# A change to a kernel

A Trainium2 kernel in raw Bass. Each change is traced through the code before it is run; then its result is given, and at the end why.

## The inputs

The reference program's inputs, by name, type and shape:

~~~text
x: float32 [4096, 128]
adj: float32 [4096, 4096]
L0_gnn_context: float32 [4096, 256]
L0_gnn_W_common: float32 [128, 256]
L0_gnn_w_left: float32 [128]
L0_gnn_b_left: float32 []
L0_gnn_w_right: float32 [128]
L0_gnn_b_right: float32 []
L0_ffn_Wr: float32 [128, 8]
L0_ffn_br: float32 [8]
L0_ffn_ln_g: float32 [8, 128]
L0_ffn_ln_b: float32 [8, 128]
L0_ffn_W1: float32 [8, 128, 512]
L0_ffn_b1: float32 [8, 512]
L0_ffn_W2: float32 [8, 512, 128]
L0_ffn_b2: float32 [8, 128]
~~~

## The kernel

This version passes the check below. Parts that the changes do not touch are left out, as marked.

~~~python
import concourse.bass as bass
from concourse import mybir
from contextlib import ExitStack
FP32 = mybir.dt.float32
FP32R = mybir.dt.float32r
U32 = mybir.dt.uint32
ALU = mybir.AluOpType
BF16 = mybir.dt.bfloat16
I32 = mybir.dt.int32
ACT = mybir.ActivationFunctionType
AX_X = mybir.AxisListType.X
P = 128
N = 4096
D = 128
T = N // P
KC = 256 // P
IT = 4
G = T // IT
GI = IT * P
JC = 512
C = N // JC
JB = JC // P
RING = 4
NB = N // P
E = 8
H = 512
HB = H // P
DA = D + 1
SLOPE = 0.2
EPS = 1e-5
CT = 4
PAIRS = 7
XT = 8
DEEP = 4
AHEAD = 3
POST_OWN = 26
ACT_OWN = 2
POOL_OWN = 19
PW = D + 2
TR = 2 * P
REGION = N + TR
NT = 2 * N // TR + E - 1
LAST4 = (NT - 1) // 4
PADS = E * REGION
SPARE = NT - 2 * N // TR
class Count:
    def __init__(self, engine, sem):
        self.engine, self.sem, self.base, self.n = engine, sem, 0, 0
    def __call__(self, instruction):
        instruction.then_inc(self.sem, 1)
        self.n += 1
        self.wait()
    def mark(self, instruction):
        instruction.then_inc(self.sem, 1)
        self.n += 1
    def wait(self):
        self.engine.wait_ge(self.sem, self.base + self.n)
    def enter(self, i, per_step):
        self.outside, self.per_step = self.base + self.n, per_step
        self.base, self.n = self.outside + i * per_step, 0
    def leave(self, steps):
        assert self.n == self.per_step, (self.n, self.per_step)
        self.base, self.n = self.outside + steps * self.per_step, 0
def build(nc, x, adj, context, W_common, w_left, b_left, w_right, b_right,
          Wr, br, ln_g, ln_b, W1, b1, W2, b2, out):
    ctx = ExitStack()
    with ctx:
        def sb(name, shape, dt=FP32):
            return ctx.enter_context(nc.sbuf_tensor(name, shape, dt))
        def sem(name):
            return ctx.enter_context(nc.semaphore(name))
        routed_rows = nc.dram_tensor("routed_rows", (PADS + SPARE * TR, PW), FP32, kind="Internal").ap()
        results = nc.dram_tensor("results", (2 * N + (E + SPARE) * TR, D), FP32, kind="Internal").ap()
        ring = sb("adj_ring", [P, RING, IT, JC])
        mring = sb("mask_ring", [P, RING, IT, JC], BF16)
        xt = sb("x_rows", [P, T, D])
        xh_all = sb("x_norm_aug", [P, T, DA + 1])
        xh = xh_all[:, :, 0:DA]
        beta_row = sb("beta_row", [P, GI])
        wide = sb("wide", [P, 2 * E * H])
        ctx_sb = wide[:, :].rearrange("p (t k) -> p t k", t=T)
        w1 = wide[:, 0:E * H]
        w2 = wide[:, E * H:2 * E * H]
        b1c = sb("b1_columns", [P, E * HB])
        b2_row = sb("b2_row", [P, E * D])
        tbuf = sb("t_buf", [P, DEEP, GI])
        pbuf = sb("p_buf", [P, DEEP, GI])
        gsum = sb("graph_sums", [P, IT, DA])
        ident = sb("ident", [P, P])
        identb = sb("ident_bf16", [P, P], BF16)
        ones = sb("ones", [P, P])
        onesb = sb("ones_bf16", [P, P], BF16)
        before = sb("before", [P, P], BF16)
        diag = sb("diag", [P, IT, P])
        wc_sb = sb("w_common", [P, KC * P])
        wlr = sb("w_left_right", [P, 2])
        wck = sb("w_folded", [P, KC, 2])
        wrows = sb("w_folded_rows", [P, 2, KC * P])
        junk = sb("products", [P, KC * P])
        blr = sb("b_left_right", [P, 2])
        ctxT = sb("context_T", [P, 2, IT * P])
        lr = sb("left_right", [P, 2, T])
        rmax = sb("r_max", [P, 4])
        uv = sb("u_v_minus_u", [P, 3, T])
        lR = sb("left_plus_R", [P, T])
        beta = sb("beta", [P, T])
        stats = sb("stats", [P, T, 6])
        ms = sb("mean_scratch", [P, 8, T])
        half = sb("minus_half", [P, T])
        quarter_d, inverse_d, eps = (sb(n, [P, XT]) for n in ("quarter_d", "inverse_d", "eps"))
        wr_sb = sb("w_router", [P, E])
        br_row = sb("br_row", [P, E])
        iota8 = sb("iota8", [P, E])
        post_stats = sb("post_stats", [P, 2, IT, 6])
        pm = sb("post_mean_scratch", [P, 2, 8, IT])
        y1 = sb("y1", [P, IT, D])
        yT = sb("yT", [P, GI])
        lg = sb("logits", [P, IT, E])
        top = sb("top", [P, IT, 8])
        topi = sb("topi", [P, IT, 8], U32)
        lgs = sb("logits_shifted", [P, IT, E])
        chosen = sb("chosen", [P, IT, 2, E])
        picked = sb("picked", [P, IT, 2, E])
        either = sb("either", [P, IT, E], BF16)
        place = sb("place", [P, IT, E])
        carry = sb("carry", [P, E])
        region0 = sb("region_start", [P, E])
        slotf = sb("slot_fp32", [P, IT, 2])
        slot = sb("slot", [P, IT, 2], U32)
# ... lines 130 to 132 left out
        hold = sb("hold", [P, 1])
        dest = sb("dest", [P, T, 2])
        pay = sb("payload", [P, IT, 2, PW])
        padt = sb("padding", [P, 2 * E, PW])
        gcol = sb("ln_g_col", [P, E])
        bcol = sb("ln_b_col", [P, E])
        ntile = sb("tiles_per_expert", [P, 4, E])
        ntile_i = sb("tiles_per_expert_int", [P, 2, E], I32)
        kk = sb("tile_numbers", [P, NT])
        cmp = sb("tile_past_expert", [P, 2, E, NT])
        tab = sb("tile_table", [P, 4, NT])
        table = sb("tile_table_int", [P, 2, NT], I32)
        pad_at = sb("pad_rows", [P, E], I32)
        xs = sb("tile_rows", [P, 4, 2, PW])
        dq = sb("tile_dest", [P, 4, 2], U32)
        gq = sb("tile_gate", [P, 4, 2])
        xT_hi = sb("tile_T_high", [P, 2, TR], FP32R)
        xT_lo = sb("tile_T_low", [P, 2, TR], FP32R)
        yb = sb("y_biased", [P, 2, 2, D])
        yo = sb("y_out", [P, 4, 2, D])
        w1e = sb("w1_of_tile", [P, 2, 2, H], FP32R)
        hT = sb("hidden_T", [P, 2, HB, TR])
        flat = ring[:].rearrange("p a b c -> p (a b c)")
        w1_hi = flat[:, 0:E * H]
        res = flat.rearrange("p (k t d) -> p k t d", k=2, t=T)
        ps = ctx.enter_context(nc.psum_tensor("psum", [P, 8, 512], FP32))
        SUMS, TURN, Y_T, BETA = 0, 2, 6, 7
        psH, psX, psY = 0, 4, 6
        ld_small, ld_x, ld_w = sem("ld_small"), [sem(f"ld_x{k}") for k in range(T // XT)], sem("ld_w")
        ld_ctx = [sem(f"ld_ctx{k}") for k in range(T // CT)]
        ld_bias = sem("ld_bias")
        adj_ld = [sem(f"adj_loaded{k}") for k in range(RING)]
        consts, rows_sb, dots = sem("consts_ready"), sem("folded_rows_sb"), sem("dots")
# ... lines 166 to 168 left out
        rowmax, allmax, u_ready, beta_in, beta_ok = (sem(n) for n in ("rowmax", "allmax", "u_ready", "beta_in", "beta_ok"))
        diag_ready, brow_ps = sem("diag_ready"), sem("brow_ps")
        var_ready, rstd_ready = sem("var_ready"), sem("rstd_ready")
# ... lines 172 to 182 left out
        x_stats, x_norm_ok, xh_ok = sem("x_stats"), sem("x_norm_ok"), sem("xh_ok")
        h_ps, h_gelu, spares_set, spares_out = sem("h_ps"), sem("h_gelu"), sem("spares_set"), sem("spares_out")
# ... lines 185 to 190 left out
        x_v = x.rearrange("(t p) d -> p t d", p=P)
        def steps(engine, body, own=None, per_step=0):
            for q in range(4):
                body(0, q)
            with engine.Fori(1, LAST4) as h:
                if own:
                    own.enter(h - 1, 4 * per_step)
                for q in range(4):
                    body(h, q)
                if own:
                    own.leave(LAST4 - 1)
            for q in range(NT - 4 * LAST4):
                body(LAST4, q)
        def exists(h, q):
            return not (isinstance(h, int) and not 0 <= 4 * h + q < NT)
        block = ctx.enter_context(nc.Block())
        @block.sync
        def _(sp):
            def load(g, c):
                sp.dma_start(ring[:, c % RING], adj_v[g, c]).then_inc(adj_ld[c % RING], 16)
# ... lines 211 to 213 left out
            for col, b in ((0, b_left), (1, b_right)):
                sp.dma_start(blr[:, col:col + 1], b.rearrange("(a o) -> a o", a=1).broadcast_to([P, 1])).then_inc(ld_small, 16)
            def context_in(k):
                at = slice(CT * k, CT * (k + 1))
                sp.dma_start(ctx_sb[:, at], context_v[:, at]).then_inc(ld_ctx[k], 16)
            def x_in(k):
                at = slice(XT * k, XT * (k + 1))
                sp.dma_start(xt[:, at], x_v[:, at]).then_inc(ld_x[k], 16)
            for k in (0, 3, 1, 4):
                context_in(k)
# ... lines 224 to 232 left out
            load(0, 3)
            sp.wait_ge(spares_set, 1)
            sp.dma_start(routed_rows[PADS:PADS + SPARE * TR].rearrange("(j p) w -> p j w", p=P), padt[:, 0:2 * SPARE]).then_inc(spares_out, 16)
            def loads(g, last):
                for c in range(C - RING if last else C):
                    sp.wait_ge(tested, g * C + (c + 1))
                    load(g + (1 if c >= C - RING else 0), (c + RING) % C)
            loads(0, False)
            sp.wait_ge(ctxT_ps, PAIRS)
            sp.wait_ge(dots, 1)
            sp.dma_start(w1.rearrange("p (e h) -> p e h", e=E), W1.rearrange("e d h -> d e h")).then_inc(ld_w, 16)
            sp.dma_start(w2.rearrange("p (e k d) -> p e k d", e=E, k=HB), W2.rearrange("e (k p) d -> p e k d", p=P)).then_inc(ld_w, 16)
            with sp.Fori(1, G - 1) as g:
                loads(g, False)
            loads(G - 1, True)
            sp.wait_ge(pads_known, 1)
            for e in range(E):
                at = sp.value_load(pad_at[0:1, e:e + 1], min_val=e * REGION, max_val=e * REGION + N)
                sp.dma_start(routed_rows[bass.ds(at, TR)].rearrange("(a p) w -> p a w", p=P), padt[:, 2 * e:2 * e + 2]).then_inc(pads_out, 16)
            sp.wait_ge(pads_out, 16 * E)
            sp.wait_ge(table_ok, 1)
            sp.wait_ge(scattered, 16 * 2 * T)
            def rows_in(h, q):
                if not (isinstance(h, int) and h == 0):
                    sp.wait_ge(row_info, 4 * h + (q - 3))
                at = sp.value_load(table[0:1, 1, bass.ds(4 * h + q, 1)], min_val=0, max_val=PADS + (SPARE - 1) * TR)
                sp.dma_start(xs[:, q], routed_rows[bass.ds(at, TR)].rearrange("(a p) w -> p a w", p=P)).then_inc(xs_ld[q], 16)
            steps(sp, rows_in)
            for q in range(4):
                sp.wait_ge(sent[q], 32 * ((NT - q + 3) // 4))
            for k in range(4):
                for o in range(2):
                    sp.dma_start(res[:, o, 8 * k:8 * k + 8],
                                 results[o * N + k * 8 * P:o * N + (k + 1) * 8 * P].rearrange("(t p) d -> p t d", p=P)).then_inc(res_ld[k], 16)
            for k in range(4):
                sp.wait_ge(summed, k + 1)
                sp.dma_start(out_v[:, 8 * k:8 * k + 8], res[:, 0, 8 * k:8 * k + 8]).then_inc(stored, 16)
            sp.wait_ge(stored, 16 * 4)
        @block.gpsimd
        def _(pool):
            own = Count(pool, pool_own)
            for c, (s, n) in enumerate(((masked, DEEP), (p_free, DEEP), (turned, DEEP * JB), (sums_free, 2))):
                nc.gpsimd.memset(held[:, c + 1:c + 2], 0.0).then_inc(s, n)
            nc.gpsimd.memset(ones[:], 1.0).then_inc(pool_own, 1)
            own.n += 1
            own.mark(nc.gpsimd.memset(onesb[:], 1.0))
            for t, value in ((quarter_d, D / 4.0), (inverse_d, 1.0 / D), (eps, EPS)):
                own.mark(nc.gpsimd.memset(t[:], value))
            own(nc.gpsimd.memset(padt[:], 0.0))
            for dst, src, op in ((ident, ones, ALU.is_equal), (identb, onesb, ALU.is_equal)):
                nc.gpsimd.affine_select(out=dst[:], in_=src[:], compare_op=op, fill=0.0, base=0,
                                        pattern=[[-1, P]], channel_multiplier=1).then_inc(consts, 1)
            nc.gpsimd.memset(half[:], -0.5).then_inc(consts, 1)
            nc.gpsimd.affine_select(out=before[:], in_=onesb[:], compare_op=ALU.is_gt, fill=0.0, base=0,
                                    pattern=[[1, P]], channel_multiplier=-1).then_inc(consts, 1)
            nc.gpsimd.memset(xh[:, :, D:DA], 1.0).then_inc(consts, 1)
            for t, pattern, base, mult in ((iota8[:], [[1, E]], 0, 0), (region0[:], [[REGION, E]], 0, 0), (carry[:], [[REGION, E]], 0, 0),
                                           (kk[:], [[1, NT]], 0, 0)):
                nc.gpsimd.iota(t, pattern=pattern, base=base, channel_multiplier=mult,
                               allow_small_or_imprecise_dtypes=True).then_inc(consts, 1)
            nc.gpsimd.iota(dest[:], pattern=[[P, T], [N, 2]], base=0, channel_multiplier=1,
                           allow_small_or_imprecise_dtypes=True).then_inc(consts, 1)
            nc.gpsimd.iota(padt[:, :, D], pattern=[[P, 2 * E]], base=2 * N + TR * E, channel_multiplier=1,
                           allow_small_or_imprecise_dtypes=True).then_inc(spares_set, 1)
            def moments(v, m, n, ready, k):
                own.mark(nc.gpsimd.tensor_tensor(m[0], v[1], v[4], ALU.add))
                own(nc.gpsimd.tensor_tensor(m[1], v[1], v[4], ALU.subtract))
                own.mark(nc.gpsimd.tensor_tensor(m[2], v[2], v[5], ALU.add))
                own(nc.gpsimd.tensor_tensor(m[3], m[1], m[1], ALU.mult))
                own.mark(nc.gpsimd.tensor_tensor(m[5], m[0], half[:, 0:n], ALU.mult))
                own(nc.gpsimd.tensor_tensor(m[4], m[3], quarter_d[:, 0:n], ALU.mult))
                own(nc.gpsimd.tensor_tensor(m[3], m[4], m[2], ALU.add))
                own(nc.gpsimd.tensor_tensor(m[4], m[3], inverse_d[:, 0:n], ALU.mult))
                own(nc.gpsimd.tensor_tensor(m[3], m[4], eps[:, 0:n], ALU.add))
                nc.gpsimd.tensor_tensor(m[6], m[3], half[:, 0:n], ALU.pow).then_inc(ready, 1)
                pool.wait_ge(ready, k + 1)
                nc.gpsimd.tensor_tensor(m[7], m[5], m[6], ALU.mult).then_inc(ready, 1)
            def x_moments(k):
                pool.wait_ge(x_stats, k + 1)
                at = slice(XT * k, XT * (k + 1))
                moments([stats[:, at, n] for n in range(6)], [ms[:, n, at] for n in range(8)], XT, x_norm_ok, 2 * k - 2)
            pool.wait_ge(consts, 3)
            pool.wait_ge(var_ready, 1)
            nc.gpsimd.tensor_tensor(ms[:, 5, 0:XT], ms[:, 4, 0:XT], half[:, 0:XT], ALU.pow).then_inc(rstd_ready, 1)
            pool.wait_ge(rowmax, 1)
            nc.gpsimd.partition_all_reduce(rmax[:, 1:2], rmax[:, 0:1], P, bass.bass_isa.ReduceOp.max).then_inc(allmax, 1)
            def diagonal(g):
                nc.gpsimd.tensor_tensor(diag[:], ident[:].unsqueeze(1).broadcast_to([P, IT, P]),
                                        beta[:, bass.ds(IT * g, IT)].unsqueeze(2).broadcast_to([P, IT, P]), ALU.mult).then_inc(diag_ready, 1)
            pool.wait_ge(beta_ok, 1)
            diagonal(0)
            pool.dma_start(wr_sb[:], Wr).then_inc(ld_bias, 16)
            with nc.allow_non_contiguous_dma(reason="1024 elements each"):
                pool.dma_start(gcol[:], ln_g.rearrange("e d -> d e")).then_inc(ld_bias, 16)
                pool.dma_start(bcol[:], ln_b.rearrange("e d -> d e")).then_inc(ld_bias, 16)
            pool.dma_start(br_row[:], br.rearrange("(a e) -> a e", a=1).broadcast_to([P, E])).then_inc(ld_bias, 16)
            pool.dma_start(b2_row[:], b2.rearrange("(a e) d -> a (e d)", a=1).broadcast_to([P, E * D])).then_inc(ld_bias, 16)
            with nc.allow_non_contiguous_dma(reason="4096 elements"):
                pool.dma_start(b1c[:].rearrange("p (e j) -> p e j", e=E), b1.rearrange("e (j p) -> p e j", p=P)).then_inc(ld_bias, 16)
            for k in range(1, T // XT):
                x_moments(k)
            def carry_wait(done):
                pool.wait_ge(pool_held, done + 1)
                nc.gpsimd.tensor_tensor(held[:, 0:1], held[:, 0:1], held[:, 0:1], ALU.mult).then_inc(pool_held, 1)
            nc.gpsimd.memset(held[:, 0:1], 0.0).then_inc(pool_held, 1)
            def next_diagonal(g):
                pool.wait_ge(brow_ps, g + 1)
                diagonal(g + 1)
            def post_moments(g, k):
                pool.wait_ge(stats_ok, 2 * g + (k + 1))
                moments([post_stats[:, k, :, n] for n in range(6)], [pm[:, k, n] for n in range(8)], IT, norm_ok, 4 * g + 2 * k)
            def scatter(g, i):
                for k in range(2):
                    pool.indirect_dma_start(out=routed_rows, out_offset=bass.IndirectOffsetOnAxis(ap=slot[:, i, k:k + 1], axis=0),
                                            in_=pay[:, i, k], in_offset=None).then_inc(scattered, 16)
            def add_to_x(g):
                pool.wait_ge(relu_ok, g + 1)
                nc.gpsimd.tensor_tensor(xt[:, bass.ds(IT * g, IT)], xt[:, bass.ds(IT * g, IT)], y1[:], ALU.add).then_inc(x_new, 1)
            def destinations(g):
                own(nc.gpsimd.tensor_copy(pay[:, :, :, D], dest[:, bass.ds(IT * g, IT)]))
                pool.wait_ge(xn_ready, g + 1)
                pool.wait_ge(slot_ok, g + 1)
                carry_wait(g)
            def post(g, rows_before=True, diagonal_too=True):
                add_to_x(g)
                post_moments(g, 0)
                if diagonal_too:
                    next_diagonal(g + 1)
                if rows_before:
                    pool.wait_ge(scattered, 16 * 2 * IT * g)
                post_moments(g, 1)
                destinations(g)
                for i in range(IT):
                    scatter(g, i)
            def last_power(k):
                pool.wait_ge(last_var, k + 1)
                nc.gpsimd.tensor_tensor(pm[:, k, 6], pm[:, k, 3], half[:, 0:IT], ALU.pow).then_inc(norm_ok, 2)
            next_diagonal(0)
            pool.wait_ge(spares_out, 16)
            nc.gpsimd.iota(padt[:, :, D], pattern=[[P, 2 * E]], base=2 * N, channel_multiplier=1,
                           allow_small_or_imprecise_dtypes=True).then_inc(consts, 1)
            post(0, rows_before=False)
            with pool.Fori(1, G - 2) as g:
                own.enter(g - 1, POOL_OWN)
                post(g)
                own.leave(G - 3)
            add_to_x(G - 2)
            post_moments(G - 2, 0)
            pool.wait_ge(scattered, 16 * 2 * IT * (G - 2))
            post_moments(G - 2, 1)
            destinations(G - 2)
            scatter(G - 2, 0)
            scatter(G - 2, 1)
            scatter(G - 2, 2)
            last_power(0)
            scatter(G - 2, 3)
            pool.wait_ge(scattered, 16 * 2 * IT * (G - 1))
            last_power(1)
            destinations(G - 1)
            for i in range(IT):
                scatter(G - 1, i)
            def send(h, q):
                pool.wait_ge(y_gated, 4 * h + (q + 1))
                carry_wait(4 * h + (q + G))
                for a in range(2):
                    pool.indirect_dma_start(out=results, out_offset=bass.IndirectOffsetOnAxis(ap=dq[:, q, a:a + 1], axis=0),
                                            in_=yo[:, q, a], in_offset=None).then_inc(sent[q], 16)
            steps(pool, send)
        @block.scalar
        def _(act):
            own = Count(act, act_own)
            act.wait_ge(folded, 2)
            nc.scalar.activation(wrows[:].rearrange("p o k -> p (o k)"), ps[:, 4], ACT.Copy).then_inc(rows_sb, 1)
            for n in range(PAIRS):
                act.wait_ge(ctxT_ps, n + 1)
                if n >= 2:
                    act.wait_ge(ctxT_used, n - 1)
                nc.scalar.activation(ctxT[:, n % 2], ps[:, 5 + n % 2], ACT.Copy).then_inc(ctxT_sb, 1)
            act.wait_ge(allmax, 2)
            nc.scalar.activation(uv[:, 0], lr[:, 1], ACT.Exp, bias=rmax[:, 2:3]).then_inc(u_ready, 1)
            nc.scalar.activation(uv[:, 1], lr[:, 1], ACT.Exp, bias=rmax[:, 3:4], scale=SLOPE).then_inc(u_ready, 1)
            act.wait_ge(beta_in, 1)
            nc.scalar.activation(beta[:], lR[:], ACT.Exp, scale=SLOPE - 1.0).then_inc(beta_ok, 1)
            act.wait_ge(u_ready, 3)
            def save_sums(g):
                for k, (s, n) in enumerate(((first_sums, g + 1), (p_free, g * NB + (NB + DEEP)))):
                    act.wait_ge(s, n)
                    nc.scalar.activation(gsum[:, 2 * k:2 * k + 2].rearrange("p b d -> p (b d)"),
                                         ps[:, SUMS + k, 0:2 * DA], ACT.Copy).then_inc(sums_free, 1)
            def post_relu(g):
                act.wait_ge(rden_ok, g + 1)
                for i in range(IT):
                    last = nc.scalar.activation(y1[:, i], gsum[:, i, 0:D], ACT.Relu, scale=rden[:, i:i + 1])
                last.then_inc(relu_ok, 1)
            def post_norm(g, last=False):
                if last:
                    act.wait_ge(last_bias, 1)
                else:
                    act.wait_ge(norm_ok, 4 * g + 2)
                for i in range(IT):
                    last = nc.scalar.activation(y1[:, i], xt[:, bass.ds(IT * g + i, 1)].rearrange("p a d -> p (a d)"), ACT.Identity,
                                                scale=pm[:, 0, 6, i:i + 1], bias=pm[:, 0, 7, i:i + 1])
                last.then_inc(y_ready, 1)
            def post_T(g):
                act.wait_ge(yT_ps, g + 1)
                nc.scalar.activation(yT[:], ps[:, Y_T], ACT.Copy).then_inc(yT_sb, 1)
            def post_tokens(g, last=False):
                if last:
                    act.wait_ge(last_bias, 2)
                else:
                    act.wait_ge(norm_ok, 4 * g + 4)
                for i in range(IT):
                    last = nc.scalar.activation(pay[:, i, 0, 0:D], y1[:, i], ACT.Identity,
                                                scale=pm[:, 1, 6, i:i + 1], bias=pm[:, 1, 7, i:i + 1])
                own(last)
                nc.scalar.activation(pay[:, :, 1, 0:D], pay[:, :, 0, 0:D], ACT.Copy).then_inc(xn_ready, 1)
            def post_exp(g):
                act.wait_ge(lg_in, g + 1)
                nc.scalar.activation(lg[:], lgs[:], ACT.Exp).then_inc(lg_exp, 1)
            services = {2: save_sums, 7: post_relu, 17: post_norm, 21: post_T, 25: post_tokens, 27: post_exp}
            LN_NORMAL = {b + n: 8 * k + 2 * n for k, b in ((1, 6), (2, 13), (3, 21)) for n in range(4)}
            def normal_x(t):
                if t % XT == 0:
                    act.wait_ge(x_norm_ok, 2 * (t // XT))
                for t in (t, t + 1):
                    nc.scalar.activation(xh[:, t, 0:D], xt[:, t], ACT.Identity, scale=ms[:, 6, t:t + 1], bias=ms[:, 7, t:t + 1]).then_inc(xh_ok, 1)
            def scale_w1(e):
                act.wait_ge(lnb_ps, e + 1)
                at = slice(e * H, (e + 1) * H)
                nc.scalar.activation(w1[:, at], w1[:, at], ACT.Copy, scale=gcol[:, e:e + 1]).then_inc(w1_scaled, 1)
            def high_w1(e):
                act.wait_ge(tested, (G - 1) * C + (C - RING + e * H // (IT * JC) + 1))
                act.wait_ge(w1_scaled, e + 1)
                at = slice(e * H, (e + 1) * H)
                nc.scalar.activation(w1_hi[:, at].bitcast(FP32R), w1[:, at], ACT.Copy).then_inc(w1_high, 1)
            def group(g, before_it, last=False):
                act.wait_ge(brow_ps, g + 1)
# ... lines 470 to 496 left out
            def turn_out(h, q):
                if not (isinstance(h, int) and 4 * h + q < 2):
                    act.wait_ge(h_ps, 4 * h + (q - 1))
                act.wait_ge(x_turned, 4 * h + (q + 1))
                nc.scalar.activation(xT_hi[:, q % 2], ps[:, psX + q % 2, 0:TR], ACT.Copy).then_inc(xT_sb, 1)
            def gelu(h, q):
                e = act.value_load(table[0:1, 0, bass.ds(4 * h + q, 1)], min_val=0, max_val=E - 1)
                if not (isinstance(h, int) and 4 * h + q < 2):
                    act.wait_ge(y_ps, 4 * h + (q - 1))
                act.wait_ge(h_ps, 4 * h + (q + 1))
                for j in range(HB):
                    last = nc.scalar.activation(hT[:, q % 2, j], ps[:, psH + 2 * (q % 2) + j // 2, (j % 2) * TR:(j % 2 + 1) * TR],
                                                ACT.Gelu, bias=b1c[:, bass.ds(e * HB + j, 1)])
                last.then_inc(h_gelu, 1)
            act.wait_ge(bias_ready, 1)
# ... lines 512 to 514 left out
            def step(h, q):
                gelu(h, q)
                if exists(h, q + 2):
                    turn_out(h + (q + 2) // 4, (q + 2) % 4)
            steps(act, step)
        @block.vector
        def _(dve):
            own = Count(dve, dve_own)
            def centre(a, n):
                v = [stats[:, a:a + n, k] for k in range(6)]
                m = [ms[:, k, a:a + n] for k in range(6)]
                own.mark(nc.vector.tensor_tensor(m[0], v[1], v[4], ALU.add))
                own.mark(nc.vector.tensor_tensor(m[1], v[1], v[4], ALU.subtract))
                own(nc.vector.tensor_tensor(m[2], v[2], v[5], ALU.add))
                own.mark(nc.vector.tensor_scalar(m[3], m[0], 0.5, None, ALU.mult))
                own(nc.vector.tensor_tensor(m[5], m[1], m[1], ALU.mult))
                own(nc.vector.scalar_tensor_tensor(m[0], m[5], D / 4.0, m[2], ALU.mult, ALU.add))
                nc.vector.tensor_scalar(m[4], m[0], 1.0 / D, EPS, ALU.mult, ALU.add).then_inc(var_ready, 1)
            dve.wait_ge(folded, 1)
            nc.vector.tensor_copy(wck[:].rearrange("p k o -> p (k o)"), ps[:, 1, 0:2 * KC]).then_inc(folded_sb, 1)
            def stats_of(t):
                dve.wait_ge(ld_x[t // XT], 16)
                for t in range(t, t + XT // 2):
                    own.mark(nc.vector.bn_stats(stats[:, t], xt[:, t]))
                if (t + 1) % XT == 0:
                    own.wait()
                    nc.vector.memset(hold[:], 0.0).then_inc(x_stats, 1)
            def first_normal():
                dve.wait_ge(rstd_ready, 1)
                for t in range(XT):
                    own.mark(nc.vector.tensor_scalar(xh[:, t, 0:D], xt[:, t], ms[:, 3, t:t + 1], ms[:, 5, t:t + 1],
                                                     ALU.subtract, ALU.mult))
                own.wait()
            def test(g, c, k):
                if k == 0:
                    dve.wait_ge(adj_ld[c % RING], 16 * (g * (C // RING) + (c // RING + 1)))
                    dve.wait_ge(turned, g * NB + (c + 1) * JB)
                at = slice(k * IT // 2, (k + 1) * IT // 2)
                ins = nc.vector.tensor_scalar(mring[:, c % RING, at], ring[:, c % RING, at], 0.0, None, ALU.is_gt)
                if k == 1:
                    ins.then_inc(tested, 1)
            dve.wait_ge(rows_sb, 1)
            for t in range(2 * PAIRS, T):
                if t == 20:
                    stats_of(0)
                    stats_of(XT // 2)
                    centre(0, XT)
                if t % CT == 0 or t == 2 * PAIRS:
                    dve.wait_ge(ld_ctx[t // CT], 16)
                for o in range(2):
                    own(nc.vector.scalar_tensor_tensor(junk[:], ctx_sb[:, t], 1.0, wrows[:, o], ALU.mult, ALU.mult,
                                                       accum_out=lr[:, o, t:t + 1]))
            nc.vector.memset(hold[:], 0.0).then_inc(dots, 1)
            test(0, 0, 0)
            test(0, 0, 1)
            dve.wait_ge(ctxT_used, PAIRS)
            dve.wait_ge(ld_small, 5 * 16)
            for o in (1, 0):
                own.mark(nc.vector.tensor_scalar(lr[:, o, 2 * PAIRS:T], lr[:, o, 2 * PAIRS:T], blr[:, o:o + 1], None, ALU.add))
                own.mark(nc.vector.tensor_scalar(lr[:, o, 0:2 * PAIRS],
                                                 ps[:, 0, 0:4 * PAIRS].rearrange("p (t o) -> p o t", o=2)[:, o],
                                                 blr[:, o:o + 1], None, ALU.add))
            own.wait()
            nc.vector.tensor_reduce(rmax[:, 0:1], lr[:, 1], AX_X, ALU.max).then_inc(rowmax, 1)
            dve.wait_ge(allmax, 1)
            own.mark(nc.vector.tensor_scalar(rmax[:, 2:3], rmax[:, 1:2], -1.0, None, ALU.mult))
            nc.vector.tensor_scalar(rmax[:, 3:4], rmax[:, 1:2], -SLOPE, None, ALU.mult).then_inc(allmax, 1)
            nc.vector.tensor_scalar(lR[:], lr[:, 0], rmax[:, 1:2], 0.0, ALU.add, ALU.max).then_inc(beta_in, 1)
            dve.wait_ge(u_ready, 1)
            nc.vector.tensor_scalar(uv[:, 2], uv[:, 0], -1.0, None, ALU.mult).then_inc(u_ready, 1)
            first_normal()
            test(0, 1, 0)
            test(0, 1, 1)
            def post_sums(g):
                dve.wait_ge(sums_free, 2 * g + 4)
                nc.vector.reciprocal(rden[:], gsum[:, :, D]).then_inc(rden_ok, 1)
            def post_stats_of(g, k, i):
                if i == 0:
                    dve.wait_ge(y_ready if k else x_new, g + 1)
                    nc.vector.memset(hold[:], 0.0)
                for n in (i, i + 1):
                    ins = nc.vector.bn_stats(post_stats[:, k, n], y1[:, n] if k else xt[:, IT * g + n])
                    own.mark(ins)
                if i == 2:
                    own.wait()
                    nc.vector.memset(hold[:], 0.0).then_inc(stats_ok, 1)
            def post_logits(g):
                dve.wait_ge(lg_ps, g + 1)
                own.mark(nc.vector.tensor_tensor(lg[:], ps[:, Y_T, 0:IT * E].rearrange("p (i e) -> p i e", i=IT),
                                                 br_row[:].unsqueeze(1).broadcast_to([P, IT, E]), ALU.add))
            def post_logits_max(g):
                own.wait()
                own(nc.vector.tensor_reduce(rtop[:], lg[:], AX_X, ALU.max))
                nc.vector.tensor_tensor(lgs[:], lg[:], rtop[:].unsqueeze(2).broadcast_to([P, IT, E]), ALU.subtract).then_inc(lg_in, 1)
            def post_top(g):
                dve.wait_ge(lg_exp, g + 1)
                nc.vector.memset(hold[:], 0.0)
                for i in range(IT):
                    own.mark(nc.vector.max(top[:, i], lg[:, i]))
            def post_which(g):
                own.wait()
                nc.vector.memset(hold[:], 0.0)
                for i in range(IT):
                    own.mark(nc.vector.max_index(topi[:, i], top[:, i], lg[:, i]))
                own.mark(nc.vector.tensor_tensor(rtop[:], top[:, :, 0], top[:, :, 1], ALU.add))
            def post_chosen(g):
                dve.wait_ge(norm_ok, 4 * g + 3)
                own.wait()
                own.mark(nc.vector.reciprocal(rtop[:], rtop[:]))
                own(nc.vector.tensor_tensor(chosen[:], iota8[:].unsqueeze(1).unsqueeze(1).broadcast_to([P, IT, 2, E]),
                                            topi[:, :, 0:2].unsqueeze(3).broadcast_to([P, IT, 2, E]), ALU.is_equal))
                nc.vector.tensor_tensor(either[:], chosen[:, :, 0], chosen[:, :, 1], ALU.add).then_inc(either_ok, 1)
                own.mark(nc.vector.tensor_tensor(pay[:, :, :, D + 1], top[:, :, 0:2],
                                                 rtop[:].unsqueeze(2).broadcast_to([P, IT, 2]), ALU.mult))
            def post_slots(g):
                dve.wait_ge(rank_ps, g + 1)
                own(nc.vector.tensor_tensor(place[:], ps[:, Y_T, 64:64 + IT * E].rearrange("p (i e) -> p i e", i=IT),
                                            carry[:].unsqueeze(1).broadcast_to([P, IT, E]), ALU.add))
                own.mark(nc.vector.tensor_tensor(carry[:], carry[:], ps[:, Y_T, 64 + IT * E:64 + IT * E + E], ALU.add))
                own.mark(nc.vector.tensor_tensor(picked[:], chosen[:], place[:].unsqueeze(2).broadcast_to([P, IT, 2, E]), ALU.mult))
            def post_slots_out(g):
                own.wait()
                own(nc.vector.tensor_reduce(slotf[:], picked[:], AX_X, ALU.add))
                nc.vector.tensor_copy(slot[:], slotf[:]).then_inc(slot_ok, 1)
            def low_w1(e):
                at = slice(e * H, (e + 1) * H)
                dve.wait_ge(w1_high, e + 1)
                nc.vector.tensor_tensor(w1[:, at].bitcast(FP32R), w1[:, at], w1_hi[:, at], ALU.subtract).then_inc(w1_split, 1)
            def post_x(g):
                dve.wait_ge(relu_ok, g + 1)
                rows = slice(IT * g, IT * (g + 1))
                nc.vector.tensor_tensor(xt[:, rows], xt[:, rows], y1[:], ALU.add).then_inc(x_new, 1)
            def post_moments(g, k):
# ... lines 648 to 656 left out
                own(nc.vector.scalar_tensor_tensor(m[4], m[3], D / 4.0, m[2], ALU.mult, ALU.add))
                nc.vector.tensor_scalar(m[3], m[4], 1.0 / D, EPS, ALU.mult, ALU.add).then_inc(last_var, 1)
                dve.wait_ge(norm_ok, 4 * g + (2 * k + 1))
                nc.vector.tensor_tensor(m[7], m[5], m[6], ALU.mult).then_inc(last_bias, 1)
            services = {3: post_sums,
                        8: lambda g: post_stats_of(g, 0, 0), 9: lambda g: post_stats_of(g, 0, 2),
# ... lines 663 to 665 left out
            LN_STATS = {0: 8, 1: 12, 6: 16, 7: 20, 14: 24, 15: 28}
            def group(g, first, last):
                for b in range(NB):
# ... lines 669 to 679 left out
                    nc.vector.scalar_tensor_tensor(pbuf[:, b % DEEP], tbuf[:, b % DEEP], uv[:, 0, b:b + 1],
                                                   ps[:, TURN + b % DEEP].bitcast(BF16)[:, 0:GI],
                                                   ALU.add, ALU.mult).then_inc(masked, 1)
            group(0, True, False)
            dve.wait_ge(ld_bias, 6 * 16)
            dve.wait_ge(consts, 10)
            with dve.Fori(1, G - 1) as g:
                own.enter(g - 1, POST_OWN)
# ... lines 688 to 691 left out
            dve.wait_ge(lnb_ps, E)
            nc.vector.tensor_tensor(b1c[:], b1c[:], ps[:, BETA, 0:E * HB], ALU.add).then_inc(bias_ready, 1)
            post_x(G - 1)
            for k in range(2):
                post_moments(G - 1, k)
                low_w1(k)
            for b in sorted(services):
                if b >= 22:
                    services[b](G - 1)
            own.wait()
            nc.vector.tensor_copy(pad_at[:], carry[:]).then_inc(pads_known, 1)
            own(nc.vector.tensor_tensor(ntile[:, 0], carry[:], region0[:], ALU.subtract))
            own(nc.vector.tensor_scalar(ntile_i[:, 0], ntile[:, 0], float(TR - 1), None, ALU.add))
# ... lines 705 to 714 left out
            for k in range(2):
                own.mark(nc.vector.tensor_reduce(tab[:, k], cmp[:, k].rearrange("p e n -> p n e"), AX_X, ALU.add))
            own.wait()
            own.mark(nc.vector.scalar_tensor_tensor(tab[:, 2], kk[:], float(TR), tab[:, 1], ALU.mult, ALU.add))
            own(nc.vector.tensor_scalar(table[:, 0], tab[:, 0], float(E - 1), None, ALU.min))
# ... lines 720 to 722 left out
            def fetch_w1(h, q):
                e = dve.value_load(table[0:1, 0, bass.ds(4 * h + q, 1)], min_val=0, max_val=E - 1)
                if not (isinstance(h, int) and 4 * h + q < 2):
                    dve.wait_ge(h_ps, 4 * h + (q - 1))
                nc.vector.tensor_copy(w1e[:, q % 2, 0], w1_hi[:, bass.ds(e * H, H)])
                nc.vector.tensor_copy(w1e[:, q % 2, 1], w1[:, bass.ds(e * H, H)]).then_inc(w1_there, 1)
            def low_part(h, q):
                dve.wait_ge(xT_sb, 4 * h + (q + 1))
                nc.vector.tensor_tensor(xT_lo[:, q % 2], ps[:, psX + q % 2, 0:TR], xT_hi[:, q % 2].bitcast(FP32), ALU.subtract).then_inc(x_low, 1)
            def info(h, q):
                if not (isinstance(h, int) and h == 0):
                    dve.wait_ge(sent[q], 32 * h)
                dve.wait_ge(xs_ld[q], 16 * h + 16)
                nc.vector.tensor_copy(dq[:, q], xs[:, q, :, D])
                nc.vector.tensor_copy(gq[:, q], xs[:, q, :, D + 1]).then_inc(row_info, 1)
            def out_y(h, q):
                e = dve.value_load(table[0:1, 0, bass.ds(4 * h + q, 1)], min_val=0, max_val=E - 1)
                dve.wait_ge(row_info, 4 * h + (q + 1))
                dve.wait_ge(y_ps, 4 * h + (q + 1))
                own(nc.vector.tensor_tensor(yb[:, q % 2], ps[:, psY + q % 2, 0:2 * D].rearrange("p (a d) -> p a d", a=2),
                                            b2_row[:, bass.ds(e * D, D)].unsqueeze(1).broadcast_to([P, 2, D]), ALU.add))
                nc.vector.tensor_tensor(yo[:, q], yb[:, q % 2], gq[:, q].unsqueeze(2).broadcast_to([P, 2, D]), ALU.mult).then_inc(y_gated, 1)
            dve.wait_ge(w1_split, E)
            for q in range(2):
                fetch_w1(0, q)
                low_part(0, q)
            def step(h, q):
                info(h, q)
                if exists(h, q - 1):
                    out_y(h - (1 if q == 0 else 0), (q - 1) % 4)
                if exists(h, q + 2):
                    fetch_w1(h + (q + 2) // 4, (q + 2) % 4)
                    low_part(h + (q + 2) // 4, (q + 2) % 4)
            steps(dve, step, own, 1)
            out_y(LAST4, NT - 4 * LAST4 - 1)
            for k in range(4):
                at = slice(8 * k, 8 * k + 8)
                dve.wait_ge(res_ld[k], 32)
                own(nc.vector.tensor_tensor(res[:, 0, at], res[:, 0, at], res[:, 1, at], ALU.add))
                nc.vector.tensor_tensor(res[:, 0, at], res[:, 0, at], xt[:, at], ALU.add).then_inc(summed, 1)
        @block.tensor
        def _(pe):
# ... lines 765 to 772 left out
            pe.wait_ge(folded_sb, 1)
            pe.wait_ge(consts, 2)
            def context_dot(n):
                pe.wait_ge(ctxT_sb, n + 1)
                for i in range(2):
                    for k in range(KC):
                        last = nc.tensor.matmul(ps[:, 0, 2 * (2 * n + i):2 * (2 * n + i) + 2],
                                                ctxT[:, n % 2, (2 * i + k) * P:(2 * i + k + 1) * P], wck[:, k],
                                                start=(k == 0), stop=(k == KC - 1))
                last.then_inc(ctxT_used, 1)
# ... lines 783 to 795 left out
            def beta_rows(g):
                pe.wait_ge(diag_ready, g + 1)
                nc.tensor.matmul(ps[:, BETA], ones[:], diag[:].rearrange("p a b -> p (a b)"), start=True, stop=True).then_inc(brow_ps, 1)
            def turn(g, b):
                c = b // JB
                if b % JB == 0:
                    pe.wait_ge(tested, g * C + (c + 1))
                pe.wait_ge(masked, g * NB + (b + 1))
                for i in range(IT):
                    last = nc.tensor.transpose(ps[:, TURN + b % DEEP].bitcast(BF16)[:, i * P:(i + 1) * P],
                                               mring[:, c % RING, i, (b % JB) * P:(b % JB + 1) * P], identb[:])
                last.then_inc(turned, 1)
            def add_up(g, b, first):
                pe.wait_ge(masked, g * NB + (b + 1 + DEEP))
                if first and b >= XT:
                    pe.wait_ge(xh_ok, b - XT + 1)
                for i in range(IT):
                    if b == 0 and i % 2 == 0:
# ... lines 814 to 820 left out
            def post_T(g):
                pe.wait_ge(y_ready, g + 1)
                for i in range(IT):
                    last = nc.tensor.transpose(ps[:, Y_T, i * P:(i + 1) * P], y1[:, i], ident[:])
                last.then_inc(yT_ps, 1)
            def post_logits(g):
                pe.wait_ge(yT_sb, g + 1)
                for i in range(IT):
                    last = nc.tensor.matmul(ps[:, Y_T, i * E:(i + 1) * E], yT[:, i * P:(i + 1) * P], wr_sb[:], start=True, stop=True)
                last.then_inc(lg_ps, 1)
            def post_ranks(g):
                pe.wait_ge(either_ok, g + 1)
                for i in range(IT + 1):
                    at = ps[:, Y_T, 64 + i * E:64 + (i + 1) * E]
                    parts = [(onesb, j) for j in range(i)] + ([(before, i)] if i < IT else [])
                    for n, (m, j) in enumerate(parts):
                        last = nc.tensor.matmul(at, m[:], either[:, j], start=(n == 0), stop=(n == len(parts) - 1))
                last.then_inc(rank_ps, 1)
# ... lines 839 to 854 left out
            def fold(e):
                if e == 0:
                    pe.wait_ge(ld_w, 32)
                for j in range(HB):
                    last = nc.tensor.matmul(ps[:, BETA, e * HB + j:e * HB + j + 1],
                                            w1[:, e * H + j * P:e * H + (j + 1) * P], bcol[:, e:e + 1], start=True, stop=True)
                last.then_inc(lnb_ps, 1)
# ... lines 862 to 871 left out
            def rows_T(h, q):
                pe.wait_ge(xs_ld[q], 16 * h + 16)
                if not (isinstance(h, int) and 4 * h + q < 2):
                    pe.wait_ge(x_low, 4 * h + (q - 1))
                for a in range(2):
                    last = nc.tensor.transpose(ps[:, psX + q % 2, a * P:(a + 1) * P], xs[:, q, a, 0:D], ident[:])
                last.then_inc(x_turned, 1)
            def up(h, q):
                pe.wait_ge(w1_there, 4 * h + (q + 1))
                pe.wait_ge(x_low, 4 * h + (q + 1))
                if not (isinstance(h, int) and 4 * h + q < 2):
                    pe.wait_ge(h_gelu, 4 * h + (q - 1))
                for j in range(HB):
                    at = ps[:, psH + 2 * (q % 2) + j // 2, (j % 2) * TR:(j % 2 + 1) * TR]
                    for n, (part, rows) in enumerate(((0, xT_hi), (0, xT_lo), (1, xT_hi))):
                        last = nc.tensor.matmul(at, w1e[:, q % 2, part, j * P:(j + 1) * P], rows[:, q % 2],
                                                start=(n == 0), stop=(n == 2))
                last.then_inc(h_ps, 1)
            def down(h, q):
                e = pe.value_load(table[0:1, 0, bass.ds(4 * h + q, 1)], min_val=0, max_val=E - 1)
                pe.wait_ge(h_gelu, 4 * h + (q + 1))
                if not (isinstance(h, int) and 4 * h + q < 2):
                    pe.wait_ge(y_gated, 4 * h + (q - 1))
                for a in range(2):
                    for j in range(HB):
                        last = nc.tensor.matmul(ps[:, psY + q % 2, a * D:(a + 1) * D], hT[:, q % 2, j, a * P:(a + 1) * P],
                                                w2[:, bass.ds(e * H + j * D, D)], start=(j == 0), stop=(j == HB - 1))
                last.then_inc(y_ps, 1)
# ... lines 900 to 903 left out
            def step(h, q):
                if exists(h, q + 2):
                    rows_T(h + (q + 2) // 4, (q + 2) % 4)
                if exists(h, q + 1):
                    up(h + (q + 1) // 4, (q + 1) % 4)
                down(h, q)
            steps(pe, step)
_INS = ['x', 'adj', 'L0_gnn_context', 'L0_gnn_W_common', 'L0_gnn_w_left', 'L0_gnn_b_left', 'L0_gnn_w_right',
        'L0_gnn_b_right', 'L0_ffn_Wr', 'L0_ffn_br', 'L0_ffn_ln_g', 'L0_ffn_ln_b', 'L0_ffn_W1', 'L0_ffn_b1',
        'L0_ffn_W2', 'L0_ffn_b2']
def kernel(**inputs):
# ... lines 915 to 919 left out
    for name in _INS:
# ... lines 921 to 924 left out
        args.append(nc.dram_tensor(f"in_{name}", a.shape, mybir.dt.from_np(a.dtype), kind="ExternalInput").ap())
    args.append(nc.dram_tensor("out", (N, D), FP32, kind="ExternalOutput").ap())
# ... lines 927 to 930 left out
~~~

## The check

Each version is built for the chip and then run in the instruction-level simulator with its race detector on. The run must end, and the outputs must be finite and agree with the reference within bounds. A version can fail by a data race, a semaphore race, a deadlock, NaN or inf, wrong values, a read of memory that it has not written, or a refusal by the build. The simulator fills memory that was never written with NaN and refuses most reads of bytes that still belong to an earlier tile. The race detector takes semaphore waits and drains, with what follows from them, as order. Queue order serves between TensorE's matmuls and transposes, except in the row-tile case below; on another engine it does not order a compute instruction's write after an earlier compute instruction's read, whatever the distance. It also counts as data races, when nothing orders them, two engines on one PSUM bank and 32-partition quadrant, reads included; two matmuls from different row tiles of one tiling mode into one bank and quadrant; and two Pool instructions in which different Q7 cores both read or both write the same 16 partitions, the cores being counted from each operand's start partition. A wait on an engine's compute instruction covers its earlier compute instructions. Most reads of SBUF or PSUM bytes last written under another tensor's name are refused, padding included.

## Change 1, to the kernel above

~~~diff
--- before.py
+++ after.py
@@ -53,8 +53,8 @@
     def mark(self, instruction):
         instruction.then_inc(self.sem, 1)
         self.n += 1
-    def wait(self):
-        self.engine.wait_ge(self.sem, self.base + self.n)
+    def wait(self, but=0):
+        self.engine.wait_ge(self.sem, self.base + self.n - but)
     def enter(self, i, per_step):
         self.outside, self.per_step = self.base + self.n, per_step
         self.base, self.n = self.outside + i * per_step, 0
@@ -96,7 +96,7 @@
         wlr = sb("w_left_right", [P, 2])
         wck = sb("w_folded", [P, KC, 2])
         wrows = sb("w_folded_rows", [P, 2, KC * P])
-        junk = sb("products", [P, KC * P])
+        junk = sb("products", [P, 2, KC * P])
         blr = sb("b_left_right", [P, 2])
         ctxT = sb("context_T", [P, 2, IT * P])
         lr = sb("left_right", [P, 2, T])
@@ -279,19 +279,35 @@
             for t, value in ((quarter_d, D / 4.0), (inverse_d, 1.0 / D), (eps, EPS)):
                 own.mark(nc.gpsimd.memset(t[:], value))
             own(nc.gpsimd.memset(padt[:], 0.0))
-            for dst, src, op in ((ident, ones, ALU.is_equal), (identb, onesb, ALU.is_equal)):
-                nc.gpsimd.affine_select(out=dst[:], in_=src[:], compare_op=op, fill=0.0, base=0,
-                                        pattern=[[-1, P]], channel_multiplier=1).then_inc(consts, 1)
-            nc.gpsimd.memset(half[:], -0.5).then_inc(consts, 1)
-            nc.gpsimd.affine_select(out=before[:], in_=onesb[:], compare_op=ALU.is_gt, fill=0.0, base=0,
-                                    pattern=[[1, P]], channel_multiplier=-1).then_inc(consts, 1)
-            nc.gpsimd.memset(xh[:, :, D:DA], 1.0).then_inc(consts, 1)
-            for t, pattern, base, mult in ((iota8[:], [[1, E]], 0, 0), (region0[:], [[REGION, E]], 0, 0), (carry[:], [[REGION, E]], 0, 0),
-                                           (kk[:], [[1, NT]], 0, 0)):
-                nc.gpsimd.iota(t, pattern=pattern, base=base, channel_multiplier=mult,
-                               allow_small_or_imprecise_dtypes=True).then_inc(consts, 1)
-            nc.gpsimd.iota(dest[:], pattern=[[P, T], [N, 2]], base=0, channel_multiplier=1,
-                           allow_small_or_imprecise_dtypes=True).then_inc(consts, 1)
+            nc.gpsimd.iota(padt[:, :, D], pattern=[[P, 2 * E]], base=2 * N + TR * E, channel_multiplier=1,
+                           allow_small_or_imprecise_dtypes=True).then_inc(spares_set, 1)
+            def moments(v, m, n, ready, k):
+                own.mark(nc.gpsimd.tensor_tensor(m[0], v[1], v[4], ALU.add))
+                own(nc.gpsimd.tensor_tensor(m[1], v[1], v[4], ALU.subtract))
+                own.mark(nc.gpsimd.tensor_tensor(m[2], v[2], v[5], ALU.add))
+                own(nc.gpsimd.tensor_tensor(m[3], m[1], m[1], ALU.mult))
+                own.mark(nc.gpsimd.tensor_tensor(m[5], m[0], half[:, 0:n], ALU.mult))
+                own(nc.gpsimd.tensor_tensor(m[4], m[3], quarter_d[:, 0:n], ALU.mult))
+                own(nc.gpsimd.tensor_tensor(m[3], m[4], m[2], ALU.add))
+                own(nc.gpsimd.tensor_tensor(m[4], m[3], inverse_d[:, 0:n], ALU.mult))
+                own(nc.gpsimd.tensor_tensor(m[3], m[4], eps[:, 0:n], ALU.add))
+                nc.gpsimd.tensor_tensor(m[6], m[3], half[:, 0:n], ALU.pow).then_inc(ready, 1)
+                pool.wait_ge(ready, k + 1)
+                nc.gpsimd.tensor_tensor(m[7], m[5], m[6], ALU.mult).then_inc(ready, 1)
+            def x_moments(k):
+                pool.wait_ge(x_stats, k + 1)
+                at = slice(XT * k, XT * (k + 1))
+                moments([stats[:, at, n] for n in range(6)], [ms[:, n, at] for n in range(8)], XT, x_norm_ok, 2 * k - 2)
+            pool.wait_ge(consts, 3)
+            pool.wait_ge(var_ready, 1)
+            nc.gpsimd.tensor_tensor(ms[:, 5, 0:XT], ms[:, 4, 0:XT], half[:, 0:XT], ALU.pow).then_inc(rstd_ready, 1)
+            pool.wait_ge(rowmax, 1)
+            nc.gpsimd.partition_all_reduce(rmax[:, 1:2], rmax[:, 0:1], P, bass.bass_isa.ReduceOp.max).then_inc(allmax, 1)
+            def diagonal(g):
+                nc.gpsimd.tensor_tensor(diag[:], ident[:].unsqueeze(1).broadcast_to([P, IT, P]),
+                                        beta[:, bass.ds(IT * g, IT)].unsqueeze(2).broadcast_to([P, IT, P]), ALU.mult).then_inc(diag_ready, 1)
+            pool.wait_ge(beta_ok, 1)
+            diagonal(0)
             nc.gpsimd.iota(padt[:, :, D], pattern=[[P, 2 * E]], base=2 * N + TR * E, channel_multiplier=1,
                            allow_small_or_imprecise_dtypes=True).then_inc(spares_set, 1)
             def moments(v, m, n, ready, k):
@@ -329,8 +345,20 @@
             pool.dma_start(b2_row[:], b2.rearrange("(a e) d -> a (e d)", a=1).broadcast_to([P, E * D])).then_inc(ld_bias, 16)
             with nc.allow_non_contiguous_dma(reason="4096 elements"):
                 pool.dma_start(b1c[:].rearrange("p (e j) -> p e j", e=E), b1.rearrange("e (j p) -> p e j", p=P)).then_inc(ld_bias, 16)
-            for k in range(1, T // XT):
-                x_moments(k)
+            for dst, src, op in ((ident, ones, ALU.is_equal), (identb, onesb, ALU.is_equal)):
+                nc.gpsimd.affine_select(out=dst[:], in_=src[:], compare_op=op, fill=0.0, base=0,
+                                        pattern=[[-1, P]], channel_multiplier=1).then_inc(consts, 1)
+            nc.gpsimd.memset(half[:], -0.5).then_inc(consts, 1)
+            nc.gpsimd.affine_select(out=before[:], in_=onesb[:], compare_op=ALU.is_gt, fill=0.0, base=0,
+                                    pattern=[[1, P]], channel_multiplier=-1).then_inc(consts, 1)
+            nc.gpsimd.memset(xh[:, :, D:DA], 1.0).then_inc(consts, 1)
+            for t, pattern, base, mult in ((iota8[:], [[1, E]], 0, 0), (region0[:], [[REGION, E]], 0, 0), (carry[:], [[REGION, E]], 0, 0),
+                                           (kk[:], [[1, NT]], 0, 0)):
+                nc.gpsimd.iota(t, pattern=pattern, base=base, channel_multiplier=mult,
+                               allow_small_or_imprecise_dtypes=True).then_inc(consts, 1)
+            nc.gpsimd.iota(dest[:], pattern=[[P, T], [N, 2]], base=0, channel_multiplier=1,
+                           allow_small_or_imprecise_dtypes=True).then_inc(consts, 1)
+            x_moments(1)
             def carry_wait(done):
                 pool.wait_ge(pool_held, done + 1)
                 nc.gpsimd.tensor_tensor(held[:, 0:1], held[:, 0:1], held[:, 0:1], ALU.mult).then_inc(pool_held, 1)
@@ -368,6 +396,8 @@
                 pool.wait_ge(last_var, k + 1)
                 nc.gpsimd.tensor_tensor(pm[:, k, 6], pm[:, k, 3], half[:, 0:IT], ALU.pow).then_inc(norm_ok, 2)
             next_diagonal(0)
+            x_moments(2)
+            x_moments(3)
             pool.wait_ge(spares_out, 16)
             nc.gpsimd.iota(padt[:, :, D], pattern=[[P, 2 * E]], base=2 * N, channel_multiplier=1,
                            allow_small_or_imprecise_dtypes=True).then_inc(consts, 1)
@@ -562,8 +592,10 @@
                 if t % CT == 0 or t == 2 * PAIRS:
                     dve.wait_ge(ld_ctx[t // CT], 16)
                 for o in range(2):
-                    own(nc.vector.scalar_tensor_tensor(junk[:], ctx_sb[:, t], 1.0, wrows[:, o], ALU.mult, ALU.mult,
-                                                       accum_out=lr[:, o, t:t + 1]))
+                    own.mark(nc.vector.scalar_tensor_tensor(junk[:, o], ctx_sb[:, t], 1.0, wrows[:, o], ALU.mult, ALU.mult,
+                                                            accum_out=lr[:, o, t:t + 1]))
+                    own.wait(1)
+            own.wait()
             nc.vector.memset(hold[:], 0.0).then_inc(dots, 1)
             test(0, 0, 0)
             test(0, 0, 1)
~~~

### Trace

1. Hunks in order.
- `Count.wait` gains `but=0` and waits for `base + n - but`.
- `junk` becomes `[P, 2, KC * P]`, 2048 B per partition instead of 1024.
- Pool: the block after `own(nc.gpsimd.memset(padt[:], 0.0))` that makes `ident`, `identb`, `half`, `before`, the ones column of `xh`, `iota8`, `region0`, `carry`, `kk` and `dest` is removed. Each of these increments `consts`. In its place stands a copy of: the `padt` iota (`spares_set`), `moments`, `x_moments`, the waits on `consts`, `var_ready`, `rowmax` and `beta_ok`, the power into `ms[:, 5]`, the all-reduce and `diagonal(0)`. The original of that text still follows.
- Pool: the constants block is put after the `ld_bias` DMAs, followed by `x_moments(1)`.
- Pool: `x_moments(2)` and `x_moments(3)` go after `next_diagonal(0)`.
- DVE: the dot products write `junk[:, o]`, with `own.mark`, `own.wait(1)` and a final `own.wait()`.

2. `wait(but)`. Existing calls pass nothing, so they wait for `base + n` as before. `own(...)` also calls `self.wait()` with `but` 0, so only the dot loop changes.

3. Does `junk` fit? Bytes per partition:
- `ring` 32768, `mring` 16384, `xt` 16384, `xh_all` 16640, `beta_row` 2048, `wide` 32768, `b1c` 128, `b2_row` 4096: 121216.
- `tbuf` and `pbuf` 16384, `gsum` 2064, five identity/ones tensors 1792, `diag` 2048: 143504.
- `wc_sb`, `wlr`, `wck`, `wrows`, new `junk`: 5144. `blr` 8, `ctxT` 4096: 152752.
- `lr` through `eps` 2928, router constants 96, `post_stats` and `pm` 448, `y1` and `yT` 4096: 160320.
- `lg` through `slot` 1344, the left-out lines (presumably `held`, `rden`, `rtop`) with `hold` about 64, `dest` 256, `pay` 4160, `padt` 8320: 174464.
- `gcol`, `bcol`, `ntile`, `ntile_i` 256; with NT = 39, `kk` through `pad_at` 3620; `xs`, `dq`, `gq` 4224: 182564.
- `xT_hi`, `xT_lo` 4096, `yb` 2048, `yo` 4096, `w1e` and `hT` 16384: 209188.
The Trainium skill's SBUF page gives about 208 KiB usable on trn2. That leaves about 3,600 B, so the added 1024 B fits, small-tensor rounding included.

4. DVE dot loop. First trip, t = 14: o = 0 marks count n0+1 and waits for n0; o = 1 marks n0+2 and waits for n0+1, so the o = 0 write is finished. At t = 15, o = 0 rewrites `junk[:, 0]` after that wait, and its own wait for n0+2 finishes the o = 1 write before `junk[:, 1]` is rewritten. The alternation closes the write-after-write question. At t = 20, `stats_of` marks 4 + 4 `bn_stats` into other bytes and waits in full at its end, since (t + 1) % 8 is 0 there; `centre` then reads finished statistics. The last trip is t = 31, after which `own.wait()` covers all of `lr` before `dots`. Both `junk` slices are plain SBUF fp32 outputs, legal on VectorE. Nothing is wrong here.

5. Pool, run by hand from the top. The `held` memsets give `masked`, `p_free`, `turned` and `sums_free` their starts. `ones`, `onesb`, the three small constants and `padt` follow, and `own(...)` waits for them through `pool_own`. The iota into `padt[:, :, D]` gives `spares_set` 1. The next queue item is `pool.wait_ge(consts, 3)`. How many increments of `consts` lie before it now? In the code before the change there were two `affine_select`, `half`, `before` and `xh` (5), four iotas (9) and `dest` (10). All ten are now after the `ld_bias` DMAs, so the count from Pool at this wait is 0.

6. Can another engine supply the three? DVE has `dve.wait_ge(consts, 10)` after group 0, and Pool's block alone makes exactly 10 before its later `padt` iota (the eleventh). That matches the constant without any contribution from elsewhere. The printed lines of PE only wait: `pe.wait_ge(consts, 2)`. The printed lines of SP, ACT and DVE never increment it. Some lines of ACT and PE are left out, but the count of 10 is already full, and the Pool block is printed whole. So `consts` stays 0.

7. What follows from the stopped Pool queue? The sequencer handles its own queue in order, so the constants block behind the wait is never issued. PE passes `folded_sb` at most, then stops at `pe.wait_ge(consts, 2)`; `context_dot` never runs. DVE can do its dot products, `stats_of`, `centre` (which gives `var_ready`) and `test(0, 0, ...)`, since `turned` starts at 16 and asks for JB = 4. It then stops at `dve.wait_ge(ctxT_used, PAIRS)`. ACT waits for `allmax` 2 or earlier for `ctxT_ps` or `ctxT_used`. SP stops at waits on `tested` or `ctxT_ps`. No engine can bring `consts` to 3.

8. The duplicate text behind the wait. A second iota writes `padt[:, :, D]` while SP's spare-rows DMA may read it, and `spares_set` gets a second increment. Is this met first? It stands after `pool.wait_ge(consts, 3)`, `var_ready`, `rowmax` and `beta_ok` in the Pool queue, so it is never issued. The doubled `allmax` and `diag_ready` increments lie behind the same wait. `diagonal(0)` would read `ident` unwritten, and the power would read `half` unwritten, yet both are out of reach too.

9. Does anything executed earlier race? The first `padt` iota is ordered after its memset by `own`. SP's DMA waits for `spares_set` 1 and no later write of `padt` is issued. `x_moments(2)` and `x_moments(3)` after `next_diagonal(0)` are also unreachable. The part of DVE that runs was settled in step 4.

10. Weighing. The hang is certain on every schedule: Pool waits for `consts` 3 ahead of the only instructions that raise it. The possible races, extra semaphore increments and unwritten reads all stand behind that wait. The build has room and no printed operand is illegal. The forecast is a deadlock with Pool at its first `consts` wait and PE at its own.

Verdict before the run: it deadlocks (chance of passing: 2 in 100).

### Result

The version deadlocked.

~~~text
DeadlockException: Deadlock detected!
simulate(): machine quiescent with 7 timeline(s) still parked — deadlock:
  Core 0: PL waits for an instruction of its own.
  The program has branches, so an instruction said to be still to come may never run.
  Core 0: PL is stuck at I-532 (EventSemaphore, just before kernel.py:303): consts_ready (Sem119) is 0 and must be >= 3. PL I-552 (TensorScalarAffineSelect, kernel.py:349) would add 1, but comes 19 instructions after this wait, on the same engine; 10 more instructions would add to it.
  Core 0: PE is stuck at I-3753 (EventSemaphore, just before kernel.py:822): consts_ready (Sem119) is 0 and must be >= 2. PL I-552 (TensorScalarAffineSelect, kernel.py:349) would add 1, but comes 19 instructions after I-532, where PL is stuck; 10 more instructions would add to it.
  Core 0: DVE is stuck at I-2183 (EventSemaphore, just before kernel.py:605): ctxT_used (Sem130) is 0 and must be >= 7. PE I-3766 (Matmult, kernel.py:811) would add 1, but comes 12 instructions after I-3753, where PE is stuck; 6 more instructions would add to it.
  Core 0: SP is stuck at I-78 (DMACopy, kernel.py:210): adj_tested (Sem140) is 1 and must be >= 2. DVE I-2209 (TensorScalarPtr, kernel.py:583) would add 1, but comes 20 instructions after I-2183, where DVE is stuck; 22 more instructions would add to it.
  Core 0: ACT is stuck at I-1077 (Activation, kernel.py:440): ctxT_ps (Sem128) is 0 and must be >= 1. PE I-3757 (Matmult, kernel.py:822) would add 1, but comes 4 instructions after I-3753, where PE is stuck; 6 more instructions would add to it.
~~~

## Trying a fix

Step 5 found it: PL at I-532 needs `consts_ready` 3 and reads 0; I-552 comes 19 instructions later. PE, DVE, SP and ACT follow. Three constants must precede the wait, the copied text must go, and PE must wait for the deferred ones column.

~~~diff
--- before.py
+++ after.py
@@ -280,33 +280,8 @@
                 own.mark(nc.gpsimd.memset(t[:], value))
             own(nc.gpsimd.memset(padt[:], 0.0))
-            nc.gpsimd.iota(padt[:, :, D], pattern=[[P, 2 * E]], base=2 * N + TR * E, channel_multiplier=1,
-                           allow_small_or_imprecise_dtypes=True).then_inc(spares_set, 1)
-            def moments(v, m, n, ready, k):
-                own.mark(nc.gpsimd.tensor_tensor(m[0], v[1], v[4], ALU.add))
-                own(nc.gpsimd.tensor_tensor(m[1], v[1], v[4], ALU.subtract))
-                own.mark(nc.gpsimd.tensor_tensor(m[2], v[2], v[5], ALU.add))
-                own(nc.gpsimd.tensor_tensor(m[3], m[1], m[1], ALU.mult))
-                own.mark(nc.gpsimd.tensor_tensor(m[5], m[0], half[:, 0:n], ALU.mult))
-                own(nc.gpsimd.tensor_tensor(m[4], m[3], quarter_d[:, 0:n], ALU.mult))
-                own(nc.gpsimd.tensor_tensor(m[3], m[4], m[2], ALU.add))
-                own(nc.gpsimd.tensor_tensor(m[4], m[3], inverse_d[:, 0:n], ALU.mult))
-                own(nc.gpsimd.tensor_tensor(m[3], m[4], eps[:, 0:n], ALU.add))
-                nc.gpsimd.tensor_tensor(m[6], m[3], half[:, 0:n], ALU.pow).then_inc(ready, 1)
-                pool.wait_ge(ready, k + 1)
-                nc.gpsimd.tensor_tensor(m[7], m[5], m[6], ALU.mult).then_inc(ready, 1)
-            def x_moments(k):
-                pool.wait_ge(x_stats, k + 1)
-                at = slice(XT * k, XT * (k + 1))
-                moments([stats[:, at, n] for n in range(6)], [ms[:, n, at] for n in range(8)], XT, x_norm_ok, 2 * k - 2)
-            pool.wait_ge(consts, 3)
-            pool.wait_ge(var_ready, 1)
-            nc.gpsimd.tensor_tensor(ms[:, 5, 0:XT], ms[:, 4, 0:XT], half[:, 0:XT], ALU.pow).then_inc(rstd_ready, 1)
-            pool.wait_ge(rowmax, 1)
-            nc.gpsimd.partition_all_reduce(rmax[:, 1:2], rmax[:, 0:1], P, bass.bass_isa.ReduceOp.max).then_inc(allmax, 1)
-            def diagonal(g):
-                nc.gpsimd.tensor_tensor(diag[:], ident[:].unsqueeze(1).broadcast_to([P, IT, P]),
-                                        beta[:, bass.ds(IT * g, IT)].unsqueeze(2).broadcast_to([P, IT, P]), ALU.mult).then_inc(diag_ready, 1)
-            pool.wait_ge(beta_ok, 1)
-            diagonal(0)
+            for dst, src, op in ((ident, ones, ALU.is_equal), (identb, onesb, ALU.is_equal)):
+                nc.gpsimd.affine_select(out=dst[:], in_=src[:], compare_op=op, fill=0.0, base=0,
+                                        pattern=[[-1, P]], channel_multiplier=1).then_inc(consts, 1)
+            nc.gpsimd.memset(half[:], -0.5).then_inc(consts, 1)
             nc.gpsimd.iota(padt[:, :, D], pattern=[[P, 2 * E]], base=2 * N + TR * E, channel_multiplier=1,
                            allow_small_or_imprecise_dtypes=True).then_inc(spares_set, 1)
@@ -346,8 +321,4 @@
             with nc.allow_non_contiguous_dma(reason="4096 elements"):
                 pool.dma_start(b1c[:].rearrange("p (e j) -> p e j", e=E), b1.rearrange("e (j p) -> p e j", p=P)).then_inc(ld_bias, 16)
-            for dst, src, op in ((ident, ones, ALU.is_equal), (identb, onesb, ALU.is_equal)):
-                nc.gpsimd.affine_select(out=dst[:], in_=src[:], compare_op=op, fill=0.0, base=0,
-                                        pattern=[[-1, P]], channel_multiplier=1).then_inc(consts, 1)
-            nc.gpsimd.memset(half[:], -0.5).then_inc(consts, 1)
             nc.gpsimd.affine_select(out=before[:], in_=onesb[:], compare_op=ALU.is_gt, fill=0.0, base=0,
                                     pattern=[[1, P]], channel_multiplier=-1).then_inc(consts, 1)
@@ -840,4 +811,6 @@
             def add_up(g, b, first):
                 pe.wait_ge(masked, g * NB + (b + 1 + DEEP))
+                if first and b == 0:
+                    pe.wait_ge(consts, 5)
                 if first and b >= XT:
                     pe.wait_ge(xh_ok, b - XT + 1)
~~~

`ident`, `identb` and `half` now raise `consts` to 3 before the first wait, and one copy of the reductions remains. The other seven constants stay late and bring the count to 10 without needing PE. The new PE wait for 5 covers the ones column of `xh`. Risks: left-out code relying on the old order, and the dot loop's first wait, which asks for a count of 0. Both look smaller than the cured fault. Chance of passing: 83 in 100.

The patched version passed the check.

The run confirms the cure: the wait is passed, and the repaired version was not run on a chip. `ident`, `identb` and `half` give up their late place. "Without needing PE" is false: `beta_ok` follows `dve.wait_ge(ctxT_used, PAIRS)`, though PE raises that earlier. "PE must wait" guesses at left-out lines; untested alone, that hunk is not proven. Keeping the `xh` memset before `diagonal(0)`, where the starting kernel has it, may serve instead of that wait.

## Why change 1 failed

An in-order queue cannot pass a wait that cannot reach its count without increments that lie behind it in that queue; the code and the message give this rule. Before the change, the constants block stood ahead of Pool's first `consts` wait. The Trainium skill's page on debugging hangs names an unsatisfiable set of semaphore waits as a usual cause of a kernel-level hang, so a chip would hang too (not run).

The trace in hindsight. The forecast was right. Step 5 decided it, by counting the increments of `consts` before the wait, and step 6 excluded other sources from the printed lines. The message settles what step 7 left open: ACT is at `ctxT_ps`, SP at `tested` 1 of 2. Step 3 guessed the left-out tensors ("presumably `held`, `rden`, `rtop`"); its sum recounts to 209188, and the program did build. Step 4 goes too far with "all of `lr`": the loop writes only columns 14 to 31 of each half, and the others are written after `dots`, from PSUM; the deadlock does not turn on this. The doubled increments and early reads of `half` and `ident` in step 8 were never reached. The patched version has the duplicates removed and three constants back in front; the other seven stay late.

To carry over. When a block that raises a semaphore is moved down its own engine's queue, check that every wait on that semaphore can still reach its count without an increment that itself comes after that wait, in the same queue or through other engines, and check whether the text put in its place duplicates code that follows.
